# A change to a kernel

A Trainium2 kernel in raw Bass. Each change is traced through the code before it is run; then its result is given, and at the end why.

## The inputs

From the reference program:

~~~python
kernel_name = 'mk_gnn_ffn_d4_gnn_r32_202eb6'
~~~

The reference program's inputs, by name, type and shape:

~~~text
x: float32 [3125, 256]
src: int32 [50000]
dst: int32 [50000]
L0_gnn_W: float32 [256, 256]
L0_gnn_att_src: float32 [4, 64]
L0_gnn_att_dst: float32 [4, 64]
L0_gnn_bias: float32 [256]
L0_ffn_router_w: float32 [8, 256]
L0_ffn_w1: float32 [8, 256, 256]
L0_ffn_b1: float32 [8, 256]
L0_ffn_w2: float32 [8, 256, 256]
L0_ffn_b2: float32 [8, 256]
L1_gnn_W1: float32 [256, 256]
L1_gnn_a1_src: float32 [4, 64]
L1_gnn_a1_dst: float32 [4, 64]
L1_gnn_W2: float32 [256, 256]
L1_gnn_a2_src: float32 [1, 256]
L1_gnn_a2_dst: float32 [1, 256]
L1_ffn_U_i: float32 [256, 256]
L1_ffn_V_i: float32 [256, 256]
L1_ffn_b_i: float32 [256]
L1_ffn_U_f: float32 [256, 256]
L1_ffn_V_f: float32 [256, 256]
L1_ffn_b_f: float32 [256]
L1_ffn_U_c: float32 [256, 256]
L1_ffn_V_c: float32 [256, 256]
L1_ffn_b_c: float32 [256]
L1_ffn_U_o: float32 [256, 256]
L1_ffn_V_o: float32 [256, 256]
L1_ffn_b_o: float32 [256]
L2_gnn_W1: float32 [256, 256]
L2_gnn_b1: float32 [256]
L2_gnn_W2: float32 [256, 256]
L2_gnn_b2: float32 [256]
L2_gnn_W3: float32 [256, 256]
L2_gnn_b3: float32 [256]
L2_ffn_Wr: float32 [256, 8]
L2_ffn_br: float32 [8]
L2_ffn_ln_g: float32 [8, 256]
L2_ffn_ln_b: float32 [8, 256]
L2_ffn_W1: float32 [8, 256, 1024]
L2_ffn_b1: float32 [8, 1024]
L2_ffn_W2: float32 [8, 1024, 256]
L2_ffn_b2: float32 [8, 256]
L3_gnn_W: float32 [256, 256]
L3_ffn_Wg: float32 [256, 8]
L3_ffn_bg: float32 [8]
L3_ffn_W1: float32 [8, 256, 512]
L3_ffn_b1: float32 [8, 512]
L3_ffn_W2: float32 [8, 512, 256]
L3_ffn_b2: float32 [8, 256]
~~~

## The kernel

This version passes the check below. Parts that the changes do not touch are left out, as marked.

~~~python
import concourse.bass as bass
from concourse import mybir
from contextlib import ExitStack, contextmanager
N, E, D = 3125, 50000, 256
P, T = 125, 25
HUGE = 1.0e30
CAP = 3.0e38
TOL = 2.0 ** -18
EPS = 1e-5
W, FOLD, ROWE = 17, 782, 3070
SLOTS = 56
ROWS, LINE, LIST = 4 * W, 32 * 5, 96 * 5
# ... lines 13 to 21 left out
    def by(self, k=1, times=1):
        self.count += k * times
        return self.sem, k
    def at(self, n):
        return self.sem, self.base + n
# ... lines 27 to 49 left out
class Core:
# ... lines 51 to 67 left out
    def softs(self, name, n):
        return [self.sig(f"{name}{i}", "_soft") for i in range(n)]
# ... lines 70 to 75 left out
    def sigs(self, name, n):
        return [self.sig(f"{name}{i}") for i in range(n)]
# ... lines 78 to 87 left out
def indirect(ap):
    return bass.IndirectOffsetOnAxis(ap, 0)
# ... lines 90 to 227 left out
class EdgeTable:
    def __init__(self, k, c):
# ... lines 230 to 251 left out
        self.found_in = k.softs("found_in", 5)
# ... lines 253 to 279 left out
    def gpsimd(self, e):
# ... lines 281 to 288 left out
        for t in range(T):
            e.indirect_dma_start(self.found[t][:, :], None, rows,
                                 indirect(self.rowi[:, t:t + 1])).then_inc(*self.found_in[t // 5].by(16))
# ... lines 292 to 553 left out
    def tensor_first(self, e):
        e.wait_ge(*self.wn_in.at(16))
        e.wait_ge(*self.ab_in.at(16))
        for x in range(2):
            for c in range(2):
                m = e.matmul(self.k.PS[:, 7, 64 * x:64 * x + 2 * self.H], self.wn[:, c, x * 128:x * 128 + 128],
                             self.ab[:, c, :], start=c == 0, stop=c == 1)
        m.then_inc(*self.wa_full.by())
        e.wait_ge(*self.wa_out.at(1))
    def scalar_first(self, e):
        e.wait_ge(*self.wa_full.at(1))
        src = self.k.PS[:, 7, 0:128].rearrange("p (x n) -> p x n", x=2)[:, :, 0:2 * self.H]
        e.activation(self.w[:, :, D:self.n], src, ACT.Copy).then_inc(*self.wa_out.by())
    def banks(self, i):
        return (6 + 2 * i) % 8
    def tensor(self, e):
        k = self.k
        e.wait_ge(*self.w_in.at(16))
        for i, ts in enumerate(PAIRS):
            if i < 4:
                self.turned.wait(e, 3 + i)
            else:
                self.turned.wait(e, 6)
                e.wait_ge(*self.out.at(i - 3))
            for n, t in enumerate(ts):
                for h in range(2):
                    m = e.matmul(k.PS[0:P, self.banks(i) + n, 0:self.n], self.turned.XT[:, h, t * P:t * P + P],
                                 self.w[:, h, :], start=h == 0, stop=h == 1)
            m.then_inc(*self.full.by())
    def scalar(self, e):
        k = self.k
        e.wait_ge(*self.ones_set.at(1))
        for i, ts in enumerate(PAIRS):
            n, b = len(ts), self.banks(i)
            e.wait_ge(*self.full.at(i + 1))
            for x, t in enumerate(ts):
                e.activation(self.ones()[:, t, :, 0:self.C],
                             k.PS[0:P, b + x, 0:D].rearrange("p (h c) -> p h c", c=self.C), ACT.Copy)
            e.activation(self.HA[:, ts[0]:ts[0] + n, self.terms:self.terms + 2 * self.H],
                         k.PS[0:P, b:b + n, D:self.n], ACT.Copy).then_inc(*self.out.by())
    def vector(self, e):
        e.wait_ge(*self.out.at(13))
        e.tensor_copy(self.SD[:, :, :], self.HA[:, :, self.terms:self.terms + 2 * self.H]).then_inc(
            *self.terms_out.by())
class ToTable:
    def __init__(self, k, heads):
        self.k, self.heads, self.out = k, heads, k.sig("table_out")
    def sync(self, e):
        h = self.heads
        rows = self.k.HR.rearrange("(t p) c -> p t c", p=P)
        for i0, i1 in ((0, 4), (4, 7), (7, 10), (10, 12), (12, 13)):
            t0, t1 = 2 * i0, min(2 * i1, T)
            e.wait_ge(*h.out.at(i1))
            two_starts(e, rows[:, t0:t1, :], h.HA[:, t0:t1, 0:h.terms + h.H], self.out)
    def sync_end(self, e):
        e.wait_ge(*self.out.now())
def by_edges(k, HA, SD, loops, close, odd):
    nc = k.nc
    with ExitStack() as ctx:
        ioP, part = k.sb(ctx, [128, P], bf16), k.sb(ctx, [128, T])
        egs = [k.sb(ctx, [128, W, 4]) for _ in range(6)]
        id16 = k.sb(ctx, [128, 128], bf16)
        ids = [k.sb(ctx, [128, W], i32) for _ in range(3)]
        hgs = [k.sb(ctx, [128, W, 264]) for _ in range(4)]
        dts = [k.sb(ctx, [128, W, P], bf16) for _ in range(2)]
        wides = [k.sb(ctx, [128, W, P]) for _ in range(2)]
        DT = k.sb(ctx, [P, W, 128], bf16)
        sls = [k.sb(ctx, [128, W, 5]) for _ in range(2)]
        rows, picks = ([k.sb(ctx, [ROWS, n]) for _ in range(2)] for n in (LIST, P))
        hot_rows = k.sb(ctx, [ROWS, 4 * P])
        off, mx, M = k.sb(ctx, [P, 96]), k.sb(ctx, [P, 4, 96]), k.sb(ctx, [P, 4])
        dm = k.sb(ctx, [P, 9])
        dms = [k.sb(ctx, [P, 3, 9], bf16) for _ in range(2)]
        terms, part9 = k.sb(ctx, [128, W, 9]), k.sb(ctx, [P, 9])
        ses = [k.sb(ctx, [P, 4]) for _ in range(3)]
        lgs = [k.sb(ctx, [128, W, 4]) for _ in range(2)]
        alphas = [k.sb(ctx, [128, W, 4]) for _ in range(2)]
        shares = k.PS[:, 0, 0:4 * W].rearrange("p (w h) -> p w h", h=4)
        rel = k.PS[:, 0, 4 * W:5 * W]
        acc = k.sb(ctx, [P, 4, 65])
        eg_last, rel_last = k.sb(ctx, [128, W, 4]), k.sb(ctx, [128, W])
        adj = Adjacency(k, ctx, odd, id16)
        numbered = k.sig("numbered")
        eg_in, hg_in = k.sigs("eg_in", 6), k.softs("hg_in", 4)
        last_in, last_dt = k.sig("last_eg_in"), k.sig("last_dt_made")
        lin_out, rows_in, picked = k.sigs("lin_out", 2), k.sigs("rows_in", 2), k.sig("rows_picked")
        numbers_spread, hot_rows_made, picks_out = k.sig("numbers_spread"), k.sig("hot_rows_made"), k.sig("picks_out")
        vs = k.sig("vstep")
        idx_made, dt_made, listed_out, sl_made = (
            k.sig(s) for s in ("idx_made", "dt_made", "listed_out", "sl_made"))
        self_made, self_exp, logit_made, logit_exp = (
            k.sig(s) for s in ("self_made", "self_exp", "logit_made", "logit_exp"))
        expanded, dt_turned, summed = k.sig("expanded"), k.sig("dt_turned"), k.sig("summed")
        set16, widened = k.sig("id16_set"), k.sig("widened")
        rows_token, dm_token, turned_token, terms_token, dt_token, bank_token, wide_token, scaled_token, sum_token = (
            k.token(s) for s in ("rows_token", "dm_token", "turned_token", "terms_token", "dt_token", "bank_token",
                               "wide_token", "scaled_token", "sum_token"))
        close.signals(k)
        def sum_bank(b):
            return 6 if b < T - 1 else 1
        with k.block() as block:
            @block.gpsimd
            def _(e):
                iota(e, ioP[:, :], [[1, P]]).then_inc(*numbered.by())
                iota(e, part[:, :], [[P, T]], up=1).then_inc(*numbered.by())
                adj.gpsimd(e)
                for i in range(T):
                    e.wait_ge(*idx_made.at(i + 1))
# ... lines 662 to 667 stand in the diff
            def _(e):
                def records(b, eg, arrived):
                    row = nc.values_load(
                        k.at[0:1, b:b + 1], engines=[mybir.EngineType.SP], min_val=0, max_val=ROWE - 128,
                        skip_runtime_bounds_check_because="the edges before a block by W, less a half")
                    e.dma_start(eg[:, :, :].rearrange("p w k -> p (w k)"),
                                k.EP[bass.ds(row, 128), :]).then_inc(*arrived.by(16))
                for b in range(4):
                    records(b, egs[b], eg_in[b])
                if odd:
                    records(T - 1, eg_last, last_in)
                if loops:
                    for g, ts in enumerate(GROUPS):
                        e.wait_ge(*hot_rows_made.at(g + 1))
                        e.dma_start(k.PICK[:, ts[0] * P:(ts[-1] + 1) * P],
                                    hot_rows[:, 0:len(ts) * P]).then_inc(*picks_out.by(16))
                for b in range(T):
                    x = b % 2
                    e.wait_ge(*sl_made.at(b + 1))
                    e.dma_start(k.LIN[x][0:ROWS * LINE].rearrange("(p c) -> p c", p=128),
                                sls[x][:, :, :].rearrange("p w c -> p (w c)")).then_inc(*lin_out[x].by(16))
                    if b >= 2:
                        e.wait_ge(*picked.at(b - 1))
                    if loops:
                        e.wait_ge(*picks_out.at(16 * (b // 4 + 1)))
                    e.dma_start(picks[x][:, :], k.PICK[:, b * P:b * P + P]).then_inc(*rows_in[x].by(16))
                    e.wait_ge(*lin_out[x].at(16 * (b // 2 + 1)))
                    for n in range(3):
                        e.dma_start(rows[x][:, n * LINE:n * LINE + LINE],
                                    k.LIN[x][n * LINE:n * LINE + ROWS * LINE].rearrange(
                                        "(r c) -> r c", c=LINE)).then_inc(*rows_in[x].by(16))
                    e.wait_ge(*rows_in[x].at(64 * (b // 2 + 1)))
                    e.sem_inc(rows_token.sem, 1)
                    if b + 4 < T:
                        if b >= 2:
                            e.wait_ge(*sl_made.at(b - 1))
                            e.wait_ge(*dt_made.at(b - 1))
                            if adj.has(b - 2):
                                adj.wait_used(e, b - 2)
                        records(b + 4, egs[(b + 4) % 6], eg_in[(b + 4) % 6])
                    if odd and b == 2:
                        adj.sync(e, T - 1)
                    if adj.has(b - 3):
                        adj.sync(e, b - 3)
                for b in range(T - 3, T):
                    if adj.has(b):
                        adj.sync(e, b)
                if odd:
                    adj.sync_end(e)
            @block.vector
            def _(e):
                e.memset(dm[:, 8:9], 1.0)
                e.tensor_copy(id16[:, :], k.ident[:, :]).then_inc(*set16.by())
                adj.vector_begin(e)
                def indices(b):
                    e.wait_ge(*eg_in[b % 6].at(16 * (b // 6 + 1)))
                    if b >= 3:
                        e.wait_ge(*hg_in[(b - 3) % 4].at(16 * W * ((b - 3) // 4 + 1)))
                    e.tensor_scalar(ids[b % 3][:, :], egs[b % 6][:, :, 3], 0.0, None,
                                    ALU.max).then_inc(*idx_made.by())
                def maxima(b):
                    ll, ds = k.PS[0:P, 4, 0:LIST].rearrange("p (e c) -> p e c", c=5), dms[b % 2]
                    d, s4 = SD[:, b, 4:8], SD[:, b, 0:4]
                    e.wait_ge(*picked.at(b + 1))
                    e.tensor_scalar(off[:, :], ll[:, :, 4], part[0:P, b:b + 1], -HUGE, ALU.not_equal,
                                    ALU.mult).then_inc(*vs.by())
                    e.wait_ge(*vs.now())
                    e.tensor_tensor(mx[:, :, :], ll[:, :, 0:4].rearrange("p e h -> p h e"),
                                    off[:, :].unsqueeze(1).broadcast_to([P, 4, 96]),
                                    ALU.add).then_inc(*listed_out.by())
                    e.wait_ge(*listed_out.now())
                    e.tensor_reduce(M[:, :], mx[:, :, :], AX.X, ALU.max).then_inc(*vs.by())
                    if loops:
                        e.wait_ge(*vs.now())
                        e.tensor_tensor(M[:, :], M[:, :], s4, ALU.max).then_inc(*vs.by())
                    e.wait_ge(*vs.now())
                    e.tensor_tensor(M[:, :], M[:, :], d, ALU.add).then_inc(*vs.by())
                    if b >= 2:
                        e.wait_ge(*expanded.at(b - 1))
                    e.tensor_copy(dm[:, 0:4], d)
                    e.wait_ge(*vs.now())
                    e.scalar_tensor_tensor(dm[:, 4:8], M[:, :], 0.2, M[:, :], ALU.mult,
                                           ALU.max).then_inc(*vs.by())
                    e.wait_ge(*vs.now())
                    e.tensor_copy(ds[:, 0, :], dm[:, :]).then_inc(*vs.by())
                    e.wait_ge(*vs.now())
                    e.tensor_tensor(part9[:, :], dm[:, :], ds[:, 0, :], ALU.subtract).then_inc(*vs.by())
                    e.wait_ge(*vs.now())
                    e.tensor_copy(ds[:, 1, :], part9[:, :]).then_inc(*vs.by())
                    e.wait_ge(*vs.now())
                    e.tensor_tensor(ds[:, 2, :], part9[:, :], ds[:, 1, :], ALU.subtract).then_inc(*vs.by())
                    e.wait_ge(*vs.now())
                    e.sem_inc(dm_token.sem, 1)
                    if loops:
                        se = ses[b % 3]
                        e.tensor_tensor(se[:, :], s4, d, ALU.add).then_inc(*vs.by())
                        e.wait_ge(*vs.now())
                        e.scalar_tensor_tensor(se[:, :], se[:, :], 0.2, se[:, :], ALU.mult,
                                               ALU.max).then_inc(*vs.by())
                        e.wait_ge(*vs.now())
                        e.tensor_tensor(se[:, :], se[:, :], dm[:, 4:8], ALU.subtract).then_inc(*self_made.by())
                def spread(b):
                    if b >= 2:
                        e.wait_ge(*lin_out[b % 2].at(16 * (b // 2)))
                    e.wait_ge(*hg_in[b % 4].at(16 * W * (b // 4 + 1)))
                    e.tensor_copy(sls[b % 2][:, :, 4:5], egs[b % 6][:, :, 0:1])
                    e.tensor_copy(sls[b % 2][:, :, 0:4], hgs[b % 4][:, :, 260:264]).then_inc(*sl_made.by())
                def hot(b):
                    e.wait_ge(*eg_in[b % 6].at(16 * (b // 6 + 1)))
                    if b == 1:
                        e.wait_ge(*widened.at(1))
                    e.tensor_scalar(rel, egs[b % 6][:, :, 0], float(b * P), None, ALU.subtract).then_inc(*vs.by())
                    if b >= 2:
                        e.wait_ge(*dt_turned.at(5 * (b - 1)))
                        e.wait_ge(*widened.at(b - 1))
                    if adj.has(b - 2):
                        adj.wait_used(e, b - 2)
                    if odd and b == 1:
                        adj.wait_used(e, T - 1)
                    e.wait_ge(*vs.now())
                    e.tensor_tensor(dts[b % 2][:, :, :], ioP[:, :].unsqueeze(1).broadcast_to([128, W, P]),
                                    rel.unsqueeze(2).broadcast_to([128, W, P]), ALU.is_equal).then_inc(*dt_made.by())
                    e.wait_ge(*dt_made.now())
                    e.sem_inc(dt_token.sem, 1)
                def last_hot():
                    e.wait_ge(*last_in.at(16))
                    e.tensor_scalar(rel_last[:, :], eg_last[:, :, 0], float((T - 1) * P), None,
                                    ALU.subtract).then_inc(*vs.by())
                    e.wait_ge(*vs.now())
                    e.tensor_tensor(dts[1][:, :, :], ioP[:, :].unsqueeze(1).broadcast_to([128, W, P]),
                                    rel_last[:, :].unsqueeze(2).broadcast_to([128, W, P]),
                                    ALU.is_equal).then_inc(*last_dt.by())
                    adj.vector_hots(e, T - 1, eg_last, range(W))
                def logits(b):
                    lg = lgs[b % 2]
                    parts = k.PS[:, 4, 0:27 * W].rearrange("p (w s c) -> p w s c", s=3, c=9)
                    e.wait_ge(*expanded.at(b + 1))
                    e.tensor_copy(terms[:, :, :], parts[:, :, 2, :]).then_inc(*vs.by())
                    for x in (1, 0):
                        e.wait_ge(*vs.now())
                        e.tensor_tensor(terms[:, :, :], terms[:, :, :], parts[:, :, x, :], ALU.add).then_inc(*vs.by())
                    e.wait_ge(*vs.now())
                    e.sem_inc(terms_token.sem, 1)
                    e.tensor_tensor(lg[:, :, :], hgs[b % 4][:, :, 260:264], terms[:, :, 0:4],
                                    ALU.add).then_inc(*vs.by())
                    e.wait_ge(*vs.now())
                    e.scalar_tensor_tensor(lg[:, :, :], lg[:, :, :], 0.2, lg[:, :, :], ALU.mult,
                                           ALU.max).then_inc(*vs.by())
                    e.wait_ge(*vs.now())
                    e.tensor_tensor(lg[:, :, :], lg[:, :, :], terms[:, :, 4:8],
                                    ALU.subtract).then_inc(*logit_made.by())
                def weigh(b):
                    al, hg = alphas[b % 2], hgs[b % 4]
                    e.wait_ge(*logit_exp.at(b + 1))
                    e.scalar_tensor_tensor(shares, al[:, :, :], CAP,
                                           terms[:, :, 8:9].broadcast_to([128, W, 4]), ALU.min,
                                           ALU.mult).then_inc(*vs.by())
                    e.wait_ge(*vs.now())
                    for w0 in range(0, W, 6):
                        w1 = min(w0 + 6, W)
                        v = hg[:, w0:w1, 0:260].rearrange("p w (h c) -> p w h c", c=65)
                        e.tensor_tensor(v, v, shares[:, w0:w1, :].unsqueeze(3).broadcast_to([128, w1 - w0, 4, 65]),
                                        ALU.mult).then_inc(scaled_token.sem, 1)
                def sums(b):
                    s = k.PS[0:P, sum_bank(b), 0:260].rearrange("p (h c) -> p h c", c=65)
                    e.wait_ge(*summed.at(b + 1))
                    if loops:
                        e.wait_ge(*self_exp.at(b + 1))
                        e.tensor_tensor(acc[:, :, :], HA[:, b, 0:260].rearrange("p (h c) -> p h c", c=65),
                                        ses[b % 3][:, :].unsqueeze(2).broadcast_to([P, 4, 65]),
                                        ALU.mult).then_inc(*vs.by())
                        e.wait_ge(*vs.now())
                        e.tensor_tensor(acc[:, :, :], acc[:, :, :], s, ALU.add).then_inc(*vs.by())
                    else:
                        e.tensor_copy(acc[:, :, :], s).then_inc(*vs.by())
                    e.wait_ge(*vs.now())
                    e.sem_inc(sum_token.sem, 1)
                    close.vector_first(e, b, acc)
                def row_numbers(g):
                    n = len(GROUPS[g]) * P
                    e.wait_ge(*numbers_spread.at(g + 1))
                    if g > 0:
                        e.wait_ge(*picks_out.at(16 * g))
                    e.tensor_scalar(hot_rows[:, 0:n], k.PS[0:ROWS, 5 + 2 * (g % 2), 0:n], part[0:ROWS, 0:1], None,
                                    ALU.is_equal).then_inc(*hot_rows_made.by())
                e.wait_ge(*numbered.at(2))
                indices(0)
                for i in range(T):
# ... lines 856 to 1125 left out
def dense_attention(k, counts, HA, SD, H1):
    nc = k.nc
    with ExitStack() as ctx:
# ... lines 1129 to 1139 left out
        ads_in, neg_in, neg_used = k.sigs("ads_in", 2), k.sigs("neg_in", 3), k.sig("neg_used")
# ... lines 1141 to 1296 left out
class AnyOrder:
# ... lines 1298 to 1320 left out
    def chunk(self, i, gather, terms):
# ... lines 1322 to 1328 left out
        with k.block() as block:
# ... lines 1330 to 1333 left out
            def _(e):
                if gather:
                    e.indirect_dma_start(self.hg[:, :], None, k.HR,
                                         indirect(self.sidx[:, 0:1])).then_inc(self.landed, 16)
                    e.wait_ge(self.landed, 16)
                if terms:
                    e.indirect_dma_start(self.dm[:, :], None, k.DM,
                                         indirect(self.didx[:, 0:1])).then_inc(self.landed, 16)
# ... lines 1342 to 1580 left out
def gat_stage(k, bias, src, WT, WN, AB, H, C, HA, SD, counts=None):
    first = bias is not None
    nc, a = k.nc, k.a
    with ExitStack() as c:
        XT = k.sb(c, [128, 2, N])
        norm = None
        if src is None:
            XN = k.sb(c, [P, T, D])
            x_in, bias_in = k.sigs("x_in", 5), k.sig("bias_in")
# ... lines 1590 to 1921 left out
class Convolution:
# ... lines 1923 to 1926 left out
    def __init__(self, k, ctx, XN, weights, biases, dis, loops, HS=None, room=None):
# ... lines 1928 to 1963 left out
        self.ad_in = k.sigs("ad_in", self.RING)
        self.w_in, self.bias_in = k.sigs("w_in", n), k.sigs("bias_in", max(1, len(biases)))
# ... lines 1966 to 2807 left out
def experts(k, keep, room, hid, scale, norm, out):
    nc = k.nc
    nh, nb, width = keep.nh, (hid + 511) // 512, keep.width
    with ExitStack() as ctx:
# ... lines 2812 to 2831 left out
        row_in, y_stored, got_in = k.softs("row_in", 4), k.softs("y_stored", 4), k.sigs("got_in", 5)
# ... lines 2833 to 2840 left out
        with k.block() as block:
# ... lines 2842 to 2855 left out
            def _(e):
                for i in range(-3, SLOTS + 2):
                    n = i + 3
                    if n < SLOTS:
                        if n >= 4:
                            e.wait_ge(*row_turned.at(n - 3))
                        e.indirect_dma_start(rows[n % 4][:, :], None, k.XR,
                                             indirect(keep.source[:, n:n + 1])).then_inc(*row_in[n % 4].by(16))
                    n = i - 2
                    if 0 <= n < SLOTS:
                        e.wait_ge(*y_out.at(n + 1))
                        e.indirect_dma_start(k.YT, indirect(keep.target[:, n:n + 1]), ys[n % 4][:, :],
# ... lines 2868 to 3055 left out
        k.at = k.sb(top, [128, T], i32)
# ... lines 3057 to 3139 left out
~~~

## The check

Each version is built for the chip and then run in the instruction-level simulator with its race detector on. The run must end, and the outputs must be finite and agree with the reference within bounds. A version can fail by a data race, a semaphore race, a deadlock, NaN or inf, wrong values, a read of memory that it has not written, or a refusal by the build. The simulator fills memory that was never written with NaN and refuses most reads of bytes that still belong to an earlier tile. The race detector takes semaphore waits and drains, with what follows from them, as order. Queue order serves between TensorE's matmuls and transposes, except in the row-tile case below; on another engine it does not order a compute instruction's write after an earlier compute instruction's read, whatever the distance. It also counts as data races, when nothing orders them, two engines on one PSUM bank and 32-partition quadrant, reads included; two matmuls from different row tiles of one tiling mode into one bank and quadrant; and two Pool instructions in which different Q7 cores both read or both write the same 16 partitions, the cores being counted from each operand's start partition. A wait on an engine's compute instruction covers its earlier compute instructions. Most reads of SBUF or PSUM bytes last written under another tensor's name are refused, padding included.

## Change 1, to the kernel above

~~~diff
--- before.py
+++ after.py
@@ -662,6 +662,8 @@
                     if i >= 4:
                         e.wait_ge(*summed.at(i - 3))
                     for w in range(W):
+                        if w >= 2:
+                            e.wait_ge(*hg_in[i % 4].at(16 * (W * (i // 4) + w - 1)))
                         e.indirect_dma_start(hgs[i % 4][:, w, :], None, k.HR,
                                              indirect(ids[i % 3][:, w:w + 1])).then_inc(*hg_in[i % 4].by(16))
             @block.sync
~~~

### Trace

1. There is one hunk, in the `@block.gpsimd` loop over `i` and `w`. For `w >= 2` it adds `e.wait_ge(*hg_in[i % 4].at(16 * (W * (i // 4) + w - 1)))` ahead of the w-th gather. It touches the four `hg_in` semaphores only. Buffers `hgs`, `ids`, their shapes and slots are unchanged, as are PSUM and the indices.

2. Who increments `hg_in[x]`? The printed increment is the gather's own `.then_inc(*hg_in[i % 4].by(16))`, W = 17 times per block, so 272 per block and slot. `softs` builds the signals with `"_soft"`; the meaning of that tag is left out. The printed `at(n)` returns `self.sem, self.base + n`, so the base shifts the threshold without altering the counting.

3. Who waits on it already? `indices(b)` waits for `16 * W * ((b - 3) // 4 + 1)` and `spread(b)` for `16 * W * (b // 4 + 1)`. Both are full-block totals. At such a total every gather issued to that slot so far has contributed all of its 16, so no other increment can stand in for a missing one.

4. Can the new wait hang? For i = 0, w = 2: gathers 0 and 1 are issued, up to 32 will arrive, and the threshold is 16. For i = 0, w = 16: 16 gathers are issued, up to 256 arrive, threshold 240. For i = 12 (slot 0, i // 4 = 3): prior total 816, w = 2 has 848 issued and threshold 832. For i = 24, w = 16: prior 1632, issued 1888, threshold 1872. The threshold is always 16 under what has been issued, so it is reached with no help from another engine. Deadlock is excluded.

5. Are the earlier blocks of a slot complete when the new round starts? For i >= 4 the queue waits `summed.at(i - 3)`, meaning block i - 4 is summed. Before that, `spread(i - 4)` on the vector queue waited for that slot's full total, and its data feeds the later steps; the tensor side is left out. With that chain, the increments in play at the new wait are those of the present block alone.

6. Which increments can meet the new wait? At i = 0, w = 2, gathers 0 and 1 are both in flight on one semaphore and the threshold is 16. Is gather 0 bound to be the one that supplies it? Nothing printed orders the two: gather 1 is issued with no wait after gather 0, since the condition starts at `w >= 2`. The Trainium skill, on DMA bandwidth and descriptors, states that a DMA's 16 increments come from engines that finish independently, and that two DMAs in flight on one semaphore let a threshold pass before the earlier one has landed. Its rule is one semaphore per in-flight slot. Thus 16 may come from gather 1, or from a mixture.

7. Could issue from one Pool queue give the order? The same page says that two DMAs through the same engine are not ordered, and that the full completion count is what counts. So queue order does not close the question. At w = 3 the threshold is 32 with up to 48 possible, and any two of three gathers, or parts of them, can meet it; the pattern repeats up to w = 16 in every block.

8. Does harmlessness excuse it? No data access leans on the new wait: gathers write distinct columns `hgs[i % 4][:, w, :]`, and consumers still wait for full totals. So no data race and no wrong values follow. The check, however, counts a wait that different increments can meet as a fault in itself.

9. How do the neighbouring signals in the same block compare? `picks_out` has intermediate thresholds, but `row_numbers(g)` waits `picks_out.at(16 * g)` before producing the rows for the next start, so only one is in flight. `rows_in` is waited at 64, the whole of its four starts. These counts leave no ambiguity, unlike the new one.

10. Weighing: space, shapes, operand legality and progress are unaffected. The one fault is the intermediate wait on a semaphore shared by two or more unordered gathers, present from the first block at i = 0, w = 2, on every schedule. The forecast is that the race detector reports a semaphore race on `hg_in`. What remains uncertain is whether it treats same-queue Pool gathers as completing in order.

Verdict before the run: it fails with a semaphore race (chance of passing: 12 in 100).

### Result

The version failed with a semaphore race.

~~~text
SemaphoreRace: Pool (I-736) waits for semaphore $155 main_soft_found_in4 >= 96, which can be met by Pool (I-730) (incremented it to 96) and also by Pool (I-733) (incremented it to 112): on hardware the wait may pass after either.
~~~

## Trying a fix

Step 6 found it. I-730 and I-733 fit gathers 0 and 1; `main_soft_found_in4` is likely a reused semaphore under `hg_in`, whose base would be 5 * 16 = 80, so 96 is base plus 16. A wait must count every gather issued; waiting at even `w` keeps two in flight.

~~~diff
--- before.py
+++ after.py
@@ -663,6 +663,6 @@
                         e.wait_ge(*summed.at(i - 3))
                     for w in range(W):
-                        if w >= 2:
-                            e.wait_ge(*hg_in[i % 4].at(16 * (W * (i // 4) + w - 1)))
+                        if w >= 2 and w % 2 == 0:
+                            e.wait_ge(*hg_in[i % 4].at(16 * (W * (i // 4) + w)))
                         e.indirect_dma_start(hgs[i % 4][:, w, :], None, k.HR,
                                              indirect(ids[i % 3][:, w:w + 1])).then_inc(*hg_in[i % 4].by(16))
~~~

At even `w` the queue has issued exactly `W * (i // 4) + w` gathers to the slot, so the threshold needs all of them, and every later increment is ordered after the wait. The count is reachable without another engine, hence no deadlock. Buffers and consumer totals stay as they were. The remaining risk is a left-out use of the reused semaphore or an assumption about its base; the message's 96 speaks against that. Chance of passing: 94 in 100.

The patched version passed the check.

The run confirms that the pairwise wait cures the race; it does not prove the likely reuse and base of 80, a guess at left-out lines, and no chip ran it. "A wait must count every gather issued" is too strict: an uncounted increment ordered after the counted ones is safe. "keeps two in flight" holds within a block; a previous block's gather 16 may overlap. Given up: gather w + 1 overlapping w for odd w.

## Why change 1 failed

Among DMAs that share a semaphore, an increment that a wait leaves uncounted must be ordered after the wait or after the counted increments. Neither held; the Trainium skill's DMA page says two DMAs in flight can fill each other's count. Before the change, the printed waits took full-block totals.

By the code, a chip would suffer no wrong data: the early wait guards no read, gathers fill separate columns, and readers wait for full totals.

The trace in hindsight. Step 6 decided it. The counts of step 4 hold: 16 of 32, 240 of 256, 832 of 848 and 1872 of 1888. In the patched version each threshold equals what has been issued to the slot, and it is still reached without another engine.

The result settles step 10's doubt: the detector does not take Pool gathers on one queue as completing in order. Steps 2 and 5 touch left-out lines, the meaning of `softs` and the tensor side, and both said so. The finding did not depend on them.

To carry over. When a wait is added between DMAs that share a semaphore and nothing else orders them, check that its threshold equals everything issued on that semaphore so far. A threshold one DMA short can be met by either DMA in flight.
